# A change to a kernel

A Trainium2 kernel in Tile. Each change is traced through the code before it is run; then its result is given, and at the end why.

## The inputs

From the reference program:

~~~python
kernel_name = 'mk_adj_resnorm_d2_adj_64_d89787'
def setup_inputs(seed: int = 0):
    np.random.seed(seed)
    _w = jnp.asarray
    def _rec_inputs():
        import jax
        import jax.numpy as jnp
        _gk = jax.random.key(seed)
        x = -0.0002928 + 1 * jax.random.normal(jax.random.fold_in(_gk, 1), (8, 2048, 64), jnp.float32)
        _a = jax.random.bernoulli(jax.random.fold_in(_gk, 2), 0.00195312, (2048, 2048))
        _a = jnp.logical_or(_a, jnp.swapaxes(_a, -1, -2))
        _a = jnp.logical_or(_a, jnp.eye(2048, dtype=bool))
        _af = _a.astype(jnp.float32)
        _af = _af / jnp.maximum(_af.sum(-1, keepdims=True), 1.0)
        adj = _af
        return x, adj
    x, adj = _rec_inputs()
    def _L0_gnn_setup():
        import jax, jax.numpy as jnp
        import numpy as np
        key = jax.random.key(seed)
        ks = jax.random.split(key, 5)
        B, N, IN, OUT, K, D = (32, 2048, 64, 64, 3, 16)
        x = jax.random.normal(ks[0], (B, N, IN), dtype=jnp.float32)
        A = jax.random.uniform(ks[1], (N, N), dtype=jnp.float32)
        A = A / jnp.sum(A, axis=-1, keepdims=True)
        embedding = jax.random.normal(ks[2], (N, D), dtype=jnp.float32) * 0.3
        weight = jax.random.normal(ks[3], (D, K, IN, OUT), dtype=jnp.float32) * 0.1
        bias = jax.random.normal(ks[4], (D, OUT), dtype=jnp.float32) * 0.1
        return {'x': x, 'A': A, 'embedding': embedding, 'weight': weight, 'bias': bias}
    _L0_gnn_all = _L0_gnn_setup()
    _L0_gnn_in = {k: v for k, v in _L0_gnn_all.items() if k in ('embedding', 'weight', 'bias', )}
    del _L0_gnn_all
    def _L1_gnn_setup():
        import jax, jax.numpy as jnp
        import numpy as np
        B, N, IN_SIZE, K, OUT = (32, 2048, 64, 2, 64)
        NUM_MATRICES = 2 * K + 1
        key = jax.random.key(seed)
        k1, k2, k3, k4 = jax.random.split(key, 4)
        inputs_and_state = jax.random.normal(k1, (B, N, IN_SIZE), dtype=jnp.float32)
        support0 = jax.random.uniform(k2, (N, N), dtype=jnp.float32) / N
        support1 = jax.random.uniform(k3, (N, N), dtype=jnp.float32) / N
        fan_in, fan_out = (IN_SIZE * NUM_MATRICES, OUT)
        std = 1.414 * np.sqrt(2.0 / (fan_in + fan_out))
        weight = jax.random.normal(k4, (fan_in, fan_out), dtype=jnp.float32) * std
        bias = jnp.zeros((OUT,), dtype=jnp.float32)
        return {'inputs_and_state': inputs_and_state, 'support0': support0, 'support1': support1, 'weight': weight, 'bias': bias}
    _L1_gnn_all = _L1_gnn_setup()
    _L1_gnn_in = {k: v for k, v in _L1_gnn_all.items() if k in ('weight', 'bias', )}
    del _L1_gnn_all
    return {
        "x": x,
        "adj": adj,
        "L0_gnn_embedding": _L0_gnn_in["embedding"],
        "L0_gnn_weight": _L0_gnn_in["weight"],
        "L0_gnn_bias": _L0_gnn_in["bias"],
        "L1_gnn_weight": _L1_gnn_in["weight"],
        "L1_gnn_bias": _L1_gnn_in["bias"],
    }
~~~

## The kernel

This version passes the check below. Parts that the changes do not touch are left out, as marked.

~~~python
from contextlib import ExitStack
import concourse.bass as bass
import concourse.tile as tile
from concourse import mybir
from concourse.masks import make_identity
from concourse._compat import with_exitstack
F32 = mybir.dt.float32
F32R = mybir.dt.float32r
I32 = mybir.dt.int32
AF = mybir.ActivationFunctionType
ALU = mybir.AluOpType
AX = mybir.AxisListType
PSUM = bass.MemoryType.PSUM
P = 128
B, N, C = 8, 2048, 64
NT = N // P
D = 16
# ... lines 18 to 25 stand in the diff
    h, j = divmod(t, NT // 2)
    return adj[h, :, :, j * P : (j + 1) * P].rearrange("k m n -> m k n")
@with_exitstack
def pattern(
    ctx: ExitStack,
    tc: tile.TileContext,
    x: bass.AP,
    xT: bass.AP,
    adj: bass.AP,
    diag: bass.AP,
    rcols: bass.AP,
    bias: bass.AP,
    pack: bass.AP,
    w0: bass.AP,
    out: bass.AP,
    flag: bass.AP,
):
    nc = tc.nc
    def pool(stack, name, bufs, **kw):
        return stack.enter_context(tc.tile_pool(name=name, bufs=bufs, **kw))
    keep = pool(ctx, "fkeep", 1)
    work = pool(ctx, "fwork", 2)
# ... lines 48 to 56 stand in the diff
    work2 = pool(layer0, "fwork2", 2)
    def bank(name):
        return psum.tile([P, 2, 512], F32, tag="ps", name=name)
    z0 = [z0pool.tile([P, B * C], F32, tag=f"z0_{k}", name=f"z0_{k}") for k in range(NT)]
    z1 = keep.tile([P, NT, B * C], F32, tag="z1", name="z1")
    z2 = keep.tile([P, NT, B * C], F32, tag="z2", name="z2")
    z = [z0, [z1[:, t, :] for t in range(NT)], [z2[:, t, :] for t in range(NT)]]
    def bc(s, t):
# ... lines 65 to 75 stand in the diff
    ebias = const.tile([P, NT, C], F32, tag="ebias", name="ebias")
    w = [const.tile([P, D, C], F32, tag=f"w{k}", name=f"w{k}") for k in range(3)]
    v = const.tile([P, 3, C], F32, tag="v", name="v")
# ... lines 79 to 88 stand in the diff
        nc.vector.memset(idle, 0.0)
        for _ in range(WARM):
            nc.tensor.matmul(pb[0][:, 0, :], lhsT=idle[:, :P], rhs=idle[:, P:], start=True, stop=True)
        nc.vector.memset(eps, EPS)
        nc.vector.memset(part, 1.0 / C)
        make_identity(nc, ident)
        for j in range(4):
            for g in range(4):
                q = slice(32 * g, 32 * g + D)
                nc.tensor.matmul(
                    pb[g // 2][:, g % 2, j * C : (j + 1) * C], lhsT=eT[q, j * P : (j + 1) * P], rhs=b0_sb[q],
                    start=True, stop=True, tile_position=(32 * g, 0),
                )
        for h in range(2):
# ... lines 103 to 183 stand in the diff
                nc.tensor.transpose(pt[:, h, j * C : (j + 1) * C], src[q, 2 * j * C : 2 * (j + 1) * C], ident[q, q])
        tt = work2.tile([P, B // 2, P], F32, tag=tag, name=tag)
        nc.scalar.copy(
            tt.rearrange("p j (h n) -> p h j n", h=2), pt[:, :, : B // 2 * C].rearrange("p h (j n) -> p h j n", n=C)
        )
        return tt
    def wide(c):
# ... lines 191 to 197 stand in the diff
        nc.scalar.activation(sd, ss, AF.Sqrt, bias=eps, scale=1.0 / C)
        r0 = col("ln_r0")
        nc.vector.reciprocal(r0, sd)
        q = col("ln_q")
        nc.vector.scalar_tensor_tensor(q, r0, -0.5, r0, ALU.mult, ALU.mult)
        nc.vector.tensor_tensor(q, q, va, ALU.mult)
        r = col("ln_r")
        nc.vector.scalar_tensor_tensor(r, q, 1.5, r0, ALU.add, ALU.mult)
        return r
    def square_sums(src, to):
        sq = work.tile([P, B, C], F32, tag="ln_sq", name="sq")
        nc.scalar.activation(sq, src, AF.Square)
        nc.vector.tensor_reduce(to, sq, AX.X, ALU.add)
    def layernorm(src):
        s = work.tile([P, B], F32, tag="ln_s", name="s")
        nc.vector.tensor_reduce(s, src, AX.X, ALU.add)
        nc.vector.tensor_tensor(s, s, part, ALU.mult)
        xc = xcpool.tile([P, B, C], F32, tag="ln_xc", name="xc")
        nc.gpsimd.tensor_tensor(xc, src, wide(s), ALU.subtract)
        ss = work.tile([P, B], F32, tag="ln_ss", name="ss")
        square_sums(xc, ss)
        nc.gpsimd.tensor_tensor(xc, xc, wide(rsqrt(ss)), ALU.mult)
        return xc
    def store(t, r):
        got = xcpool.tile([P, B, C], F32, tag="ln_xc", name="got")
        nc.gpsimd.tensor_tensor(got, bc(2, t), wide(r), ALU.mult)
        nc.scalar.dma_start(out=out[t], in_=got)
    def mix0(t, tt, between):
        acc = work.tile([P, B, C], F32, tag="acc", name="acc")
        for g in range(2):
            part = acc[:, 4 * g : 4 * g + 4, :]
            nc.gpsimd.tensor_tensor(
                part.rearrange("p (j i) c -> p j i c", j=2),
                bc(0, t)[:, 4 * g : 4 * g + 4, :].rearrange("p (i j) c -> p j i c", j=2),
# ... lines 232 to 238 stand in the diff
                for i in range(2):
                    for k in range(3):
                        for j in range(2):
                            q = slice(j * C, (j + 1) * C)
                            nc.tensor.matmul(
                                pm[:, j, i], lhsT=tt[k][q, 2 * g + i, :], rhs=w[k][q, ds, :],
                                start=(k == 0), stop=(k == 2),
                            )
                for d in range(DG):
                    dd = dg * DG + d
                    nc.vector.scalar_tensor_tensor(
# ... lines 250 to 258 stand in the diff
                    nc.tensor.matmul(
                        pm[:, j, i * 3 * C : (i + 1) * 3 * C], lhsT=hT[q, 2 * g + i, :], rhs=v[q],
                        start=True, stop=True,
                    )
            got = pm[:, :, : 6 * C].rearrange("p j (i k c) -> p j i k c", i=2, k=3)
            bs = slice(4 * g, 4 * g + 4)
            for s in range(2):
                nc.scalar.copy(bc(s, t)[:, bs, :].rearrange("p (i j) c -> p j i c", j=2), got[:, :, :, 2 - s, :])
            nc.vector.tensor_tensor(
                bc(2, t)[:, bs, :].rearrange("p (i j) c -> p j i c", j=2), got[:, :, :, 0, :],
# ... lines 269 to 362 stand in the diff
            if t + 1 < NT:
                done["tt"] = operands(t + 1)
        new = t, mix0(t, tt, between)
        tt = done.get("tt")
# ... lines 367 to 417 stand in the diff
            for i in range(8):
                k = 8 * c + i
                add_block([a], s[:, i, :], hls[k], k == 0, k == NT - 1)
# ... lines 421 to 427 stand in the diff
            if t == 11:
                late_values["scales"] = rsqrt(sums.rearrange("p t b -> p (t b)"))
# ... lines 430 to 442 stand in the diff
@with_exitstack
def general(
    ctx: ExitStack,
    tc: tile.TileContext,
    x: bass.AP,
    adj: bass.AP,
    bias: bass.AP,
    pack: bass.AP,
    w0: bass.AP,
    out: bass.AP,
):
    nc = tc.nc
    const = ctx.enter_context(tc.tile_pool(name="const", bufs=1))
    zpool = ctx.enter_context(tc.tile_pool(name="z", bufs=1))
    work = ctx.enter_context(tc.tile_pool(name="work", bufs=2))
    apool = ctx.enter_context(tc.tile_pool(name="adj", bufs=SLOTS))
    ps_hop = ctx.enter_context(tc.tile_pool(name="ps_hop", bufs=2, space=PSUM))
    ps_tp = ctx.enter_context(tc.tile_pool(name="ps_tp", bufs=2, space=PSUM))
    ps_mix = ctx.enter_context(tc.tile_pool(name="ps_mix", bufs=2, space=PSUM))
    z = [zpool.tile([P, 2, B, C], F32, tag=f"z{t}", name=f"z{t}") for t in range(NT)]
    ident = const.tile([P, P], F32, tag="ident", name="ident")
    make_identity(nc, ident)
    emb_sb = const.tile([P, NT, D], F32, tag="emb", name="emb_sb")
    ebias = const.tile([P, NT, C], F32, tag="ebias", name="ebias")
    w = [const.tile([P, D, C], F32, tag=f"w{k}", name=f"w{k}") for k in range(3)]
    v = const.tile([P, 3, C], F32, tag="v", name="v")
    bias1 = const.tile([P, C], F32, tag="bias1", name="bias1")
    def load_constants():
        nc.gpsimd.dma_start(out=emb_sb, in_=pack[:, : NT * D].rearrange("p (t d) -> p t d", d=D))
        b0_sb = work.tile([D, C], F32, tag="ln_xc", name="b0_sb")
        nc.gpsimd.dma_start(out=b0_sb, in_=bias[0:D, N // 4 :])
        for g in range(4):
            eT = work.tile([D, N // 4], F32, tag="acc", name=f"eT{g}")
            nc.gpsimd.dma_start(out=eT, in_=bias[32 * g : 32 * g + D, : N // 4])
# ... lines 477 to 482 left out
        wl = work.tile([P, 5, C], F32, tag="ln_sq", name="wl")
        nc.gpsimd.dma_start(
            out=wl, in_=pack[:, NT * D + C :].rearrange("p (k o) -> p k o", k=5)
        )
        w24 = work.tile([P, C], F32, tag="x2", name="w24")
        nc.vector.tensor_add(w24, wl[:, 2, :], wl[:, 4, :])
        nc.vector.tensor_sub(v[:, 0, :], wl[:, 0, :], w24)
        for h in range(2):
            q = slice(h * C, (h + 1) * C)
            nc.vector.tensor_add(v[q, 0, :], v[q, 0, :], ident[q, q])
        nc.vector.tensor_add(v[:, 1, :], wl[:, 1, :], wl[:, 3, :])
        nc.vector.tensor_scalar_mul(v[:, 2, :], w24, 2.0)
        nc.gpsimd.dma_start(out=bias1, in_=pack[:, NT * D : NT * D + C])
    blocks = {}
    def load_block(t, tag):
        a = apool.tile([P, NT, P], F32, tag="a", name=f"a{t}_{tag}")
        nc.sync.dma_start(out=a, in_=rows(adj, t))
# ... lines 500 to 505 left out
    def hop(t, src, ks):
        ph = ps_hop.tile([P, B, C], F32, tag="hop", name="ph")
        for j, k in enumerate(ks):
            nc.tensor.matmul(ph, lhsT=blocks[t][:, k, :], rhs=src(k), start=(j == 0), stop=(j == NT - 1))
        return ph
    def first_sums(slabs):
        accs = [ps_hop.tile([P, B, C], F32, tag="hop", name="ph") for _ in range(2)]
        accs += [ps_tp.tile([P, B, C], F32, tag="tp", name="pt") for _ in range(2)]
        for _ in range(2):
            pm = ps_mix.tile([P, 2, B, C], F32, tag="mix", name="pm")
            accs += [pm[:, 0], pm[:, 1]]
        for k in range(NT):
            for t in range(FIRST):
                nc.tensor.matmul(
                    accs[t], lhsT=slabs[k][:, t, :], rhs=z[k][:, 0], start=(k == 0), stop=(k == NT - 1)
                )
        for t in range(FIRST):
            nc.scalar.copy(z[t][:, 1], accs[t])
    def transpose(src, tag):
        tt = work.tile([P, B // 2, P], F32, tag=tag, name=tag)
        pt = ps_tp.tile([P, B // 2, P], F32, tag="tp", name="pt")
        for j in range(B // 2):
            nc.tensor.transpose(pt[:, j, :], src[:, 2 * j : 2 * j + 2, :], ident)
        nc.scalar.copy(tt, pt)
        return tt
    def layernorm(src):
        def col(name):
            return work.tile([P, B], F32, tag=name, name=name)
        def wide(c):
            return c.unsqueeze(2).to_broadcast([P, B, C])
        s = col("ln_s")
        nc.vector.tensor_reduce(s, src, AX.X, ALU.add)
        nm = col("ln_nm")
        nc.vector.tensor_scalar_mul(nm, s, -1.0 / C)
        xc = work.tile([P, B, C], F32, tag="ln_xc", name="xc")
        nc.gpsimd.tensor_tensor(xc, src, wide(nm), ALU.add)
        sq = work.tile([P, B, C], F32, tag="ln_sq", name="sq")
        nc.scalar.activation(sq, xc, AF.Square)
        ss = col("ln_ss")
        nc.vector.tensor_reduce(ss, sq, AX.X, ALU.add)
        va = col("ln_v")
        nc.vector.tensor_scalar(va, ss, 1.0 / C, EPS, ALU.mult, ALU.add)
# ... lines 548 to 554 left out
        nc.vector.tensor_scalar(q, q, -0.5, 1.5, ALU.mult, ALU.add)
        r = col("ln_r")
        nc.vector.tensor_mul(r, r0, q)
        nc.gpsimd.tensor_tensor(xc, xc, wide(r), ALU.mult)
        return xc
    def mix0(t, tt):
        acc = work.tile([P, B, C], F32, tag="acc", name="acc")
        for g in range(2):
            part = acc[:, 4 * g : 4 * g + 4, :]
            nc.gpsimd.tensor_tensor(
                part.rearrange("p (j i) c -> p j i c", j=2),
                z[t][:, 0, 4 * g : 4 * g + 4, :].rearrange("p (i j) c -> p j i c", j=2),
                ebias[:, t : t + 1, :].unsqueeze(1).to_broadcast([P, 2, 2, C]), ALU.add,
            )
            for dg in range(D // DG):
                ds = slice(dg * DG, (dg + 1) * DG)
                pm = ps_mix.tile([P, 2, 2, DG, C], F32, tag="mix", name="pm")
                for i in range(2):
                    for k in range(3):
                        for j in range(2):
                            q = slice(j * C, (j + 1) * C)
                            nc.tensor.matmul(
                                pm[:, j, i], lhsT=tt[k][q, 2 * g + i, :], rhs=w[k][q, ds, :],
                                start=(k == 0), stop=(k == 2),
                            )
                for d in range(DG):
# ... lines 581 to 585 left out
    def project(t, h, u):
        hT = transpose(h, "hT")
        for g in range(2):
            pm = ps_mix.tile([P, 2, 512], F32, tag="mix", name="pu")
            for i in range(2):
                for j in range(2):
                    q = slice(j * C, (j + 1) * C)
                    nc.tensor.matmul(
                        pm[:, j, i * 3 * C : (i + 1) * 3 * C], lhsT=hT[q, 2 * g + i, :], rhs=v[q],
                        start=True, stop=True,
                    )
            got = pm[:, :, : 6 * C].rearrange("p j (i k c) -> p j i k c", i=2, k=3)
            bs = slice(4 * g, 4 * g + 4)
            for k in range(2):
                nc.scalar.copy(u[t][:, k, bs, :].rearrange("p (i j) c -> p j i c", j=2), got[:, :, :, 2 - k, :])
            nc.vector.tensor_tensor(
                z[t][:, 0, bs, :].rearrange("p (i j) c -> p j i c", j=2), got[:, :, :, 0, :],
                bias1.unsqueeze(1).unsqueeze(1).to_broadcast([P, 2, 2, C]), ALU.add,
            )
    ks = list(range(NT))
    with tc.tile_pool(name="slab", bufs=1) as spool:
        slabs = []
        for k in range(NT):
            nc.scalar.dma_start(out=z[k][:, 0], in_=x[k])
            slabs.append(spool.tile([P, FIRST, P], F32, tag=f"s{k}", name=f"s{k}"))
# ... lines 611 to 623 left out
    ks = order
    order = next_order(order)
    behind = mixed = None
    for i, t in enumerate(order):
# ... lines 628 to 636 left out
        if behind is not None:
            mixed = bt, mix0(bt, tt)
# ... lines 639 to 643 left out
    ks = order
# ... lines 645 to 649 left out
    ks = order
    order = next_order(order)
    for i, t in enumerate(order):
        ph = hop(t, lambda k: z[k][:, 1], ks)
        acc = work.tile([P, B, C], F32, tag="acc", name="acc")
# ... lines 655 to 657 left out
def gnn_kernel(tc, x, xT, adj, diag, rcols, bias, pack, w0, out):
    nc = tc.nc
    with tc.tile_pool(name="flag", bufs=1) as fpool:
        flag = fpool.tile([1, 1], I32, tag="flag", name="flag")
        odd = pattern(tc, x, xT, adj, diag, rcols, bias, pack, w0, out, flag)
        with tc.If(odd > 0):
            general(tc, x, adj, bias, pack, w0, out)
def kernel(x, adj, L0_gnn_embedding, L0_gnn_weight, L0_gnn_bias, L1_gnn_weight, L1_gnn_bias):
# ... lines 666 to 670 left out
    def spread(a):
        to = _np.zeros((4, 32, a.shape[2]), a.dtype)
# ... lines 673 to 676 left out
    x, adj, emb = _np.asarray(x), _np.asarray(adj), _np.asarray(L0_gnn_embedding)
# ... lines 678 to 697 left out
    args = [nc.dram_tensor(k, a.shape, mybir.dt.from_np(a.dtype), kind="ExternalInput").ap() for k, a in arrays.items()]
    args.append(nc.dram_tensor("out_0", (NT, P, B, C), F32, kind="ExternalOutput").ap())
# ... lines 700 to 702 left out
    got = r.results[0]["out_0"]
    got = got.reshape(NT, P, 2, 2, 2, C).transpose(2, 4, 3, 0, 1, 5)
    return lay(got.reshape(B, N, C))
~~~

## The check

Each version is built for the chip and then run in the instruction-level simulator with its race detector on. The run must end, and the outputs must be finite and agree with the reference within bounds. A version can fail by a data race, a semaphore race, a deadlock, NaN or inf, wrong values, a read of memory that it has not written, or a refusal by the build. The simulator fills memory that was never written with NaN and refuses most reads of bytes that still belong to an earlier tile. Tile gives a tile its slot at its first write; tiles of one tag take their slots in the order in which the code first writes them, while other ready work may be reordered; a deadlock over slots is found when the kernel is built.

## Change 1, to the kernel above

~~~diff
--- before.py
+++ after.py
@@ -18,8 +18,8 @@
 DG = 4
 EPS = 1e-5
 FIRST = 8
-HL = 3
-RAW = 6
+HL = 8
+RAW = 5
 WARM = 7
 SLOTS = 3
 def rows(adj, t):
@@ -48,9 +48,11 @@
     xcpool = pool(ctx, "fxc", 4)
     rawp = pool(ctx, "fraw", RAW)
     spool = pool(ctx, "fs", 4)
+    rowpool = pool(ctx, "frow", 1, side="right")
+    scratch = pool(ctx, "fdram", 1, space=bass.MemoryType.DRAM)
     psum = pool(ctx, "fps", 4, space=PSUM)
     hops = ctx.enter_context(ExitStack())
-    hpool = pool(hops, "fhl", HL, side="right")
+    hpool = pool(ctx, "fhl", HL, side="right")
     z0pool = pool(hops, "fz0", 1, side="right")
     layer0 = ctx.enter_context(ExitStack())
     const = pool(layer0, "fconst", 1)
@@ -65,11 +67,11 @@
         return z[s][t].rearrange("p (b c) -> p b c", c=C)
     rcol = keep.tile([P, NT], F32, tag="rcol", name="rcol")
     equal = keep.tile([P, 2 * NT], F32, tag="equal", name="equal")
-    nonzero = keep.tile([P, 3 * NT], F32, tag="nonzero", name="nonzero")
+    nonzero = keep.tile([P, 2 * NT], F32, tag="nonzero", name="nonzero")
     eps = keep.tile([P, 1], F32, tag="eps", name="eps")
     part = keep.tile([P, B], F32, tag="part", name="part")
-    rrow = const.tile([P, N], F32, tag="rrow", name="rrow")
-    ident = const.tile([P, P], F32, tag="ident", name="ident")
+    rrow = rowpool.tile([P, N], F32, tag="rrow", name="rrow")
+    ident = keep.tile([P, P], F32, tag="ident", name="ident")
     pack_sb = const.tile([P, NT * D + C], F32, tag="pack", name="pack_sb")
     emb_sb = pack_sb[:, : NT * D].rearrange("p (t d) -> p t d", d=D)
     bias1 = pack_sb[:, NT * D :]
@@ -79,10 +81,15 @@
     def load(q, to, src):
         return tc.keep_in_program_order(q.dma_start(out=to, in_=src))
     late_copies = []
+    in_order = []
+    def ordered(ins):
+        if in_order:
+            tc.keep_in_program_order(ins)
     def first_constants():
         load(nc.scalar, z[0][0], x[0].rearrange("n b c -> n (b c)"))
         bias_sb = rawp.tile([P, N // 4 + C], F32, tag="raw", name="bias_sb")
         load(nc.scalar, bias_sb, bias)
+        load(nc.scalar, rcol, rcols)
         eT, b0_sb = bias_sb[:, : N // 4], bias_sb[:, N // 4 :]
         pb = [bank("pb") for _ in range(2)]
         idle = spool.tile([P, 5 * P], mybir.dt.bfloat16, tag="s", name="idle")
@@ -103,81 +110,81 @@
             to = ebias[:, 8 * h : 8 * h + 8, :].rearrange("p (g t) c -> p g (t c)", g=2)
             late_copies.append((to, pb[h][:, :, : 4 * C]))
     wl = work2.tile([P, 5, C], F32, tag="t0", name="wl")
-    loads = [(rcol, rcols), (pack_sb, pack[:, : NT * D + C])]
-    loads += [(wl.rearrange("p k o -> p (k o)"), pack[:, NT * D + C :]), (rrow, diag.to_broadcast([P, N]))]
+    loads = [(pack_sb, pack[:, : NT * D + C]), (wl.rearrange("p k o -> p (k o)"), pack[:, NT * D + C :])]
     loads += [(w[k].rearrange("p d o -> p (d o)"), w0[k]) for k in range(3)]
+    loads += [(rrow, diag.to_broadcast([P, N]))]
     def work_out_weights():
-        nc.vector.tensor_sub(w[0], w[0], w[2])
-        nc.vector.tensor_scalar_mul(w[2], w[2], 2.0)
+        ordered(nc.vector.tensor_sub(w[0], w[0], w[2]))
+        ordered(nc.vector.tensor_scalar_mul(w[2], w[2], 2.0))
         w24 = work2.tile([P, C], F32, tag="w24", name="w24")
-        nc.vector.tensor_add(w24, wl[:, 2, :], wl[:, 4, :])
-        nc.vector.tensor_sub(v[:, 0, :], wl[:, 0, :], w24)
+        ordered(nc.vector.tensor_add(w24, wl[:, 2, :], wl[:, 4, :]))
+        ordered(nc.vector.tensor_sub(v[:, 0, :], wl[:, 0, :], w24))
         for h in range(2):
             q = slice(h * C, (h + 1) * C)
-            nc.vector.tensor_add(v[q, 0, :], v[q, 0, :], ident[q, q])
-        nc.vector.tensor_add(v[:, 1, :], wl[:, 1, :], wl[:, 3, :])
-        nc.vector.tensor_scalar_mul(v[:, 2, :], w24, 2.0)
+            ordered(nc.vector.tensor_add(v[q, 0, :], v[q, 0, :], ident[q, q]))
+        ordered(nc.vector.tensor_add(v[:, 1, :], wl[:, 1, :], wl[:, 3, :]))
+        ordered(nc.vector.tensor_scalar_mul(v[:, 2, :], w24, 2.0))
         mean = work2.tile([P, 4], F32, tag="mean", name="mean")
-        nc.vector.tensor_reduce(mean[:, :3], v, AX.X, ALU.add)
-        nc.vector.tensor_reduce(mean[:, 3:], bias1, AX.X, ALU.add)
-        nc.vector.tensor_scalar_mul(mean, mean, 1.0 / C)
-        nc.vector.tensor_tensor(v, v, mean[:, :3].unsqueeze(2).to_broadcast([P, 3, C]), ALU.subtract)
-        nc.vector.tensor_tensor(bias1, bias1, mean[:, 3:].to_broadcast([P, C]), ALU.subtract)
-    in_order = []
-    def vector(ins):
-        if in_order:
-            tc.keep_in_program_order(ins)
-    def load_slab(k, n0, width):
-        raw = rawp.tile([P, width], F32, tag="raw", name="raw")
+        ordered(nc.vector.tensor_reduce(mean[:, :3], v, AX.X, ALU.add))
+        ordered(nc.vector.tensor_reduce(mean[:, 3:], bias1, AX.X, ALU.add))
+        ordered(nc.vector.tensor_scalar_mul(mean, mean, 1.0 / C))
+        ordered(nc.vector.tensor_tensor(v, v, mean[:, :3].unsqueeze(2).to_broadcast([P, 3, C]), ALU.subtract))
+        ordered(nc.vector.tensor_tensor(bias1, bias1, mean[:, 3:].to_broadcast([P, C]), ALU.subtract))
+    def load_slab(src, shape):
+        raw = rawp.tile(shape, F32, tag="raw", name="raw")
+        load(nc.sync, raw, src)
+        return raw
+    def slab(k, n0, width):
         h, j = divmod(n0, N // 2)
-        tc.keep_in_program_order(nc.sync.dma_start(out=raw, in_=adj[h, k, :, j : j + width]))
-        return raw
+        return load_slab(adj[h, k, :, j : j + width], [P, width])
     def places(raw):
         s = spool.tile(list(raw.shape), F32R, tag="s", name="s")
-        vector(nc.vector.tensor_scalar(s, raw, 0.0, None, ALU.not_equal))
+        ordered(nc.vector.tensor_scalar(s, raw, 0.0, None, ALU.not_equal))
         return s
-    def places_equal(raw, n0, count):
-        s = spool.tile(list(raw.shape), F32R, tag="s", name="s")
-        nc.vector.scalar_tensor_tensor(
-            s, raw, 0.0, rrow[:, n0 : n0 + raw.shape[1]], ALU.add, ALU.is_equal, accum_out=count
+    def test(k, h):
+        raw = slab(k, h * HALF, HALF)
+        r, count = rrow[:, h * HALF : (h + 1) * HALF], equal[:, h * NT + k : h * NT + k + 1]
+        return lambda: ordered(
+            nc.vector.scalar_tensor_tensor(raw, raw, 0.0, r, ALU.add, ALU.is_equal, accum_out=count)
         )
-        return s
-    def places_counted(raw, count):
-        s = spool.tile(list(raw.shape), F32R, tag="s", name="s")
-        nc.vector.tensor_scalar(s, raw, 0.0, 0.0, ALU.not_equal, ALU.add, accum_out=count)
-        return s
-    def halves(src, pool=hpool, tag="hl"):
-        hl = pool.tile([P, 2, B * C], F32R, tag=tag, name="hl")
-        nc.scalar.copy(hl[:, 0], src)
-        vector(nc.vector.tensor_tensor(hl[:, 1], src, hl[:, 0], ALU.subtract))
-        return hl
+    def halves(src, to):
+        ordered(nc.scalar.copy(to[0], src))
+        ordered(nc.vector.tensor_tensor(to[1], src, to[0], ALU.subtract))
+        return to
     def add_block(accs, s, hl, first, last):
         for i, a in enumerate(accs):
             for h in range(2):
                 nc.tensor.matmul(
-                    a, lhsT=s[:, i * P : (i + 1) * P], rhs=hl[:, h],
+                    a, lhsT=s[:, i * P : (i + 1) * P], rhs=hl[h],
                     start=(first and h == 0), stop=(last and h == 1),
                 )
-    def run(steps, ahead=2):
-        got = {}
-        for i in range(-ahead, len(steps)):
-            if i + ahead < len(steps):
-                got[i + ahead] = steps[i + ahead][0]()
+    todo = []
+    def run(steps, ahead=2, far=4):
+        features, got = {}, {}
+        for i in range(-far, len(steps)):
+            if i + far < len(steps):
+                features[i + far] = steps[i + far][0]()
+            if 0 <= i + ahead < len(steps):
+                got[i + ahead] = steps[i + ahead][1]()
             if i >= 0:
-                steps[i][1](*got.pop(i))
+                steps[i][2](got.pop(i), features.pop(i))
+                for _ in range(2):
+                    if todo:
+                        todo.pop(0)()
                 yield
     def banks(n):
         pairs = [bank("acc") for _ in range(n // 2)]
         return [p[:, i] for p in pairs for i in range(2)]
-    def evict(s, t, a, on_act):
+    def evict(to, t, a, on_act):
+        r = rcol[:, t : t + 1]
         if on_act:
-            got = work.tile([P, B * C], F32, tag="acc", name="got")
-            nc.scalar.activation(got, a, AF.Copy, scale=rcol[:, t : t + 1])
-            nc.gpsimd.tensor_tensor(z[s][t], z[s][t], got, ALU.add)
+            got = xcpool.tile(list(a.shape), F32, tag="ln_xc", name="got")
+            ordered(nc.scalar.activation(got, a, AF.Copy, scale=r))
+            ordered(nc.gpsimd.tensor_tensor(to, to, got, ALU.add))
         else:
-            nc.vector.scalar_tensor_tensor(z[s][t], a, rcol[:, t : t + 1], z[s][t], ALU.mult, ALU.add)
-    def transpose(src, tag):
-        pt = bank("pt")
+            ordered(nc.vector.scalar_tensor_tensor(to, a, r, to, ALU.mult, ALU.add))
+    def transpose(src, tag, pt=None):
+        pt = bank("pt") if pt is None else pt
         for j in range(B // 2):
             for h in range(2):
                 q = slice(h * C, (h + 1) * C)
@@ -191,7 +198,7 @@
         return c.unsqueeze(2).to_broadcast([P, B, C])
     def rsqrt(ss):
         def col(name):
-            return work.tile(list(ss.shape), F32, tag=f"{name}{ss.shape[1]}", name=name)
+            return (work if ss.shape[1] == B else keep).tile(list(ss.shape), F32, tag=f"{name}{ss.shape[1]}", name=name)
         va = col("ln_v")
         nc.vector.scalar_tensor_tensor(va, ss, 1.0 / C, eps.to_broadcast(list(ss.shape)), ALU.mult, ALU.add)
         sd = col("ln_sd")
@@ -232,7 +239,7 @@
                 ebias[:, t : t + 1, :].unsqueeze(1).to_broadcast([P, 2, 2, C]), ALU.add,
             )
             for dg in range(D // DG):
-                if g == 1 and dg == 2:
+                if g == 1 and dg == D // DG - 1:
                     between()
                 ds = slice(dg * DG, (dg + 1) * DG)
                 pm = bank("pm").rearrange("p j (i d c) -> p j i d c", i=2, d=DG)
@@ -250,9 +257,9 @@
                         part, pm[:, :, :, d, :].rearrange("p j i c -> p (j i) c"), emb_sb[:, t, dd : dd + 1], part, ALU.mult, ALU.add
                     )
         return layernorm(acc)
-    def project(t, hT):
+    def project(t, hT, pus=None):
         for g in range(2):
-            pm = bank("pu")
+            pm = bank("pu") if pus is None else pus[g]
             for i in range(2):
                 for j in range(2):
                     q = slice(j * C, (j + 1) * C)
@@ -269,94 +276,198 @@
                 bias1.unsqueeze(1).unsqueeze(1).to_broadcast([P, 2, 2, C]), ALU.add,
             )
     HALF = N // 2
+    Q = N // 4
+    BC = B * C // 2
+    KK = NT // 2
     first_constants()
-    def hop_x(g, k):
+    sums_of = scratch.tile([KK, 2, P, 4, Q], F32, tag="sums", name="sums_of")
+    S1, S2, S4, S3 = range(4)
+    couple = []
+    def put_together(g, kk):
+        x0, x1 = couple
+        couple.clear()
+        to = z2[:, 4 * (kk % 4) : 4 * (kk % 4) + 4, :]
+        for i, (a, b, op) in enumerate((
+            (x0[:, 1], x1[:, 1], ALU.add), (to[:, S1], x0[:, 0], ALU.subtract),
+            (x1[:, 0], to[:, S2], ALU.subtract), (x0[:, 0], x0[:, 1], ALU.subtract),
+        )):
+            ordered(nc.vector.tensor_tensor(to[:, i], a, b, op))
+        ordered(nc.gpsimd.dma_start(out=sums_of[kk, g], in_=to))
+    def hop_x(g, kk, j):
+        k = kk + KK * j
+        def features():
+            if g == 0 and k > 0:
+                load(nc.sync, z[0][k], x[k].rearrange("n b c -> n (b c)"))
         def operands():
+            hl = [hpool.tile([P, B * C], F32R, tag="hl", name="hl") for _ in range(2)]
             if g == 0 and k == 0:
-                raws = [load_slab(0, j * HALF // 2, HALF // 2) for j in range(2)]
-                hl = halves(z[0][0])
-                in_order.append(True)
-                ss = [places(raw) for raw in raws]
+                s = spool.tile([P, 2, Q], F32R, tag="s", name="s")
+                raws = [load_slab(adj[h, 0, :, :Q], [P, Q]) for h in range(2)]
+                halves(z[0][0], hl)
+                for h in range(2):
+                    ordered(nc.vector.tensor_scalar(s[:, h], raws[h], 0.0, None, ALU.not_equal))
                 for to, src in late_copies:
-                    vector(nc.vector.tensor_copy(to, src))
-                in_order.clear()
-                return ss, hl
-            if g == 0:
-                load(nc.sync, z[0][k], x[k].rearrange("n b c -> n (b c)"))
-            raw = load_slab(k, g * HALF, HALF)
-            if (g or k >= 8) and loads:
-                load(nc.sync, *loads.pop(0))
-            return [places(raw)], halves(z[0][k])
-        def use(ss, hl):
-            if k == 0:
+                    ordered(nc.vector.tensor_copy(to, src))
+                return s, hl
+            raw = load_slab(adj[:, k, :, g * Q : (g + 1) * Q].rearrange("h m n -> m h n"), [P, 2, Q])
+            return places(raw), halves(z[0][k], hl)
+        def use(got, _):
+            s, hl = got
+            if kk == 0 and j == 0:
                 accs[:] = banks(8)
-            n = 8 // len(ss)
-            for j, s in enumerate(ss):
-                add_block(accs[n * j : n * (j + 1)], s, hl, k == 0, k == NT - 1)
-            if k == NT - 1:
+            last = kk == KK - 1 and j == 1
+            add_block(accs, s.rearrange("p h n -> p (h n)"), hl, kk == 0 and j == 0, last)
+            if last:
                 for i, a in enumerate(accs):
-                    t = 8 * g + i
+                    t = 4 * g + i if i < 4 else 4 * g + i + 4
                     if i % 2:
-                        nc.vector.tensor_scalar_mul(z[1][t], a, rcol[:, t : t + 1])
+                        ordered(nc.vector.tensor_scalar_mul(z[1][t], a, rcol[:, t : t + 1]))
                     else:
-                        nc.scalar.activation(z[1][t], a, AF.Copy, scale=rcol[:, t : t + 1])
-                if g == 1:
+                        ordered(nc.scalar.activation(z[1][t], a, AF.Copy, scale=rcol[:, t : t + 1]))
+            seen = work.tile([P, 2, Q], mybir.dt.bfloat16, tag="ln_sq", name="seen")
+            i = g * NT + k
+            ordered(nc.scalar.activation(seen, s, AF.Copy, accum_out=nonzero[:, i : i + 1]))
+            couple.append(s)
+            if j == 1:
+                put_together(g, kk)
+        return features, operands, use
+    M1, M6, M7, M5, M3, M2, M4 = PRODUCTS = (
+        ((0, 0), "B11", None), (S2, "T2", None), (S3, "T3", None), (S1, "T1", (1, 1)),
+        (S4, "B22", (0, 1)), ((0, 1), "B21", (0, 0)), ((1, 1), "T4", (1, 0)),
+    )
+    def seven_products(s, to, done, first=None):
+        sums, kept = [], {}
+        def sum_of_y(kk, name):
+            def quarter(half, b):
+                return z[s][kk + KK * (half - 1)][:, (b - 1) * BC : b * BC]
+            def add(to, a, b, op):
+                ordered(nc.vector.tensor_tensor(to, a, b, op))
+                return to
+            if name[0] == "B":
+                return quarter(int(name[1]), int(name[2]))
+            if name == "T2":
+                if kk % 2 == 0:
+                    tag = "acc" if kk < KK // 2 else "ln_sq"
+                    kept[kk // 2] = work.tile([P, 2, BC], F32, tag=tag, name="t2")
+                y = kept[kk // 2][:, kk % 2]
+                return add(y, add(y, quarter(2, 2), quarter(1, 2), ALU.subtract), quarter(1, 1), ALU.add)
+            y = xcpool.tile([P, BC], F32, tag="ln_xc", name="y")
+            if name == "T4":
+                return add(y, kept[kk // 2][:, kk % 2], quarter(2, 1), ALU.subtract)
+            a, b = (quarter(1, 2), quarter(1, 1)) if name == "T1" else (quarter(2, 2), quarter(1, 2))
+            return add(y, a, b, ALU.subtract)
+        def step(p, kk):
+            which, name, finished = PRODUCTS[p]
+            def features():
+                if first is not None and (p, kk) == (1, 2):
+                    first(*sums[1])
+                hl = hpool.tile([P, 2, BC], F32R, tag="hl", name="hl")
+                return halves(sum_of_y(kk, name), [hl[:, 0], hl[:, 1]])
+            def operands():
+                if isinstance(which, tuple):
+                    S = places(slab(kk + KK * which[1], which[0] * HALF, HALF))
+                else:
+                    S = spool.tile([P, 2, Q], F32, tag="s", name="s")
+                    load(nc.sync, S, sums_of[kk, :, :, which, :].rearrange("g m n -> m g n"))
+                    S = S.rearrange("p g n -> p (g n)").bitcast(F32R)
+                if s == 1 and loads:
+                    load(nc.sync, *loads.pop(0))
+                return S
+            def use(S, hl):
+                if p == 0 and kk == 0:
+                    sums.extend([bank("accT") for _ in range(2)] for _ in range(2))
+                acc = sums[p % 2]
+                for i in range(2):
+                    for h in range(2):
+                        for c in range(2):
+                            nc.tensor.matmul(
+                                acc[i][:, c], lhsT=hl[h][:, i * P : (i + 1) * P], rhs=S[:, c * 512 : (c + 1) * 512],
+                                start=(kk == 0 and h == 0), stop=(kk == KK - 1 and h == 1),
+                            )
+                if kk < KK - 1:
+                    return
+                for i in range(2):
+                    for c in range(2):
+                        todo.append(lambda i=i, c=c: put(acc[i][:, c], i, c))
+                while p == 6 and todo:
+                    todo.pop(0)()
+                if finished is not None:
+                    todo.extend([lambda: None, lambda: None])
+                    done(*finished, acc)
+                if s == 1 and p == 4:
                     work_out_weights()
-        return operands, use
-    def hop_z1(g, k):
-        def operands():
-            i = g * NT + k
-            return places_equal(load_slab(k, g * HALF, HALF), g * HALF, equal[:, i : i + 1]), halves(z[1][k])
-        def use(s, hl):
-            if k == 0:
-                accs[:] = [bank("accT") for _ in range(B // 2)]
-            for i in range(B // 2):
-                for h in range(2):
-                    for c in range(2):
-                        nc.tensor.matmul(
-                            accs[i][:, c], lhsT=hl[:, h, i * P : (i + 1) * P], rhs=s[:, c * 512 : (c + 1) * 512],
-                            start=(k == 0 and h == 0), stop=(k == NT - 1 and h == 1),
-                        )
-            if k == NT - 1:
-                for i in range(B // 2):
-                    for c in range(2):
-                        n0, t0 = g * HALF + c * 512, 8 * g + 4 * c
-                        to = z2[:, t0 : t0 + 4, i * P : (i + 1) * P]
-                        r = rrow[:, n0 : n0 + 512].rearrange("p (t n) -> p t n", n=P)
-                        got = accs[i][:, c].rearrange("p (t n) -> p t n", n=P)
-                        if c == 0:
-                            nc.vector.tensor_tensor(to, got, r, ALU.mult)
-                        else:
-                            nc.scalar.copy(to, got)
-                            nc.gpsimd.tensor_tensor(to, to, r, ALU.mult)
-        return operands, use
+            def put(src, i, c):
+                src = src.rearrange("p (t n) -> p t n", n=P)
+                def add(where, first, op=ALU.add):
+                    ordered(nc.vector.tensor_tensor(to(*where, i, c), to(*first, i, c), src, op))
+                product = PRODUCTS[p]
+                if product is M1:
+                    ordered(nc.scalar.copy(to(0, 0, i, c), src))
+                elif product is M6:
+                    add((0, 1), (0, 0))
+                elif product is M7:
+                    add((1, 0), (0, 1))
+                elif product is M5:
+                    add((1, 1), (1, 0))
+                    add((0, 1), (0, 1))
+                else:
+                    add(finished, finished, ALU.subtract if product is M4 else ALU.add)
+            return features, operands, use
+        return [step(p, kk) for p in range(7) for kk in range(KK)]
+    def to_z2(a, b, i, c):
+        return z2[:, 8 * a + 4 * c : 8 * a + 4 * c + 4, (2 * b + i) * P : (2 * b + i + 1) * P]
+    def times_r(a, b, i, c):
+        n0 = a * HALF + c * 512
+        r = rrow[:, n0 : n0 + 512].rearrange("p (t n) -> p t n", n=P)
+        ordered(nc.gpsimd.tensor_tensor(to_z2(a, b, i, c), to_z2(a, b, i, c), r, ALU.mult))
+    def done_z2(a, b, acc):
+        for c in range(2):
+            for i in range(2):
+                todo.append(lambda i=i, c=c: times_r(a, b, i, c))
     accs = []
-    for _ in run([hop(g, k) for hop in (hop_x, hop_z1) for g in range(2) for k in range(NT)]):
+    in_order.append(True)
+    steps = [hop_x(g, kk, j) for g in range(2) for kk in range(KK) for j in range(2)]
+    for _ in run(steps + seven_products(1, to_z2, done_z2)):
         pass
+    while todo:
+        todo.pop(0)()
+    in_order.clear()
+    for _ in range(2):
+        bank("skip")
     def operands(t):
         xt = work2.tile([P, B // 2, P], F32, tag="t0", name="xt")
         nc.gpsimd.dma_start(out=xt, in_=xT[t])
         return [xt, transpose(z[1][t], "t1"), z[2][t].rearrange("p (j n) -> p j n", n=P)]
-    def hop_h(g, first, n, k):
-        def operands():
-            if g == 0 and k == NT - 1:
-                project(mixed[0], transpose(mixed[1].rearrange("p b c -> p (b c)"), "hT"))
-                layer0.close()
-            i = g * NT + k
-            return places_counted(load_slab(k, first * P, n * P), nonzero[:, i : i + 1]), halves(z[0][k])
-        def use(s, hl):
-            if k == 0:
-                accs[:] = banks(n)
-            add_block(accs, s, hl, k == 0, k == NT - 1)
-            if k == NT - 1:
-                for i, a in enumerate(accs):
-                    evict(1, first + i, a, i % 2)
-        return operands, use
-    third = run([hop_h(g, first, n, k) for g, (first, n) in enumerate(((0, 4), (8, 8), (4, 4))) for k in range(NT)])
+    zT, tpool = {}, ExitStack()
+    def first_of_h(x0, x1):
+        project(mixed[0], transpose(mixed[1].rearrange("p b c -> p (b c)"), "hT", x0), (x1, x0))
+        layer0.close()
+        in_order.append(True)
+        t_pool = pool(tpool, "fzT", 1, reuse_waits="tile")
+        for a in range(2):
+            for c in range(2):
+                zT[a, c] = t_pool.tile([P, 4, B * C], F32, tag=f"zT{a}{c}", name="zT")
+    def to_zT(a, b, i, c):
+        return zT[a, c][:, :, (2 * b + i) * P : (2 * b + i + 1) * P]
+    def done_zT(a, b, acc):
+        def back(i, c):
+            bank = acc[i][:, c].rearrange("p (u n) -> p u n", u=2)
+            for u in range(2):
+                t = 4 * i + 2 * c + u
+                for j in range(2):
+                    src = zT[a, t // 4][:, t % 4, (2 * b + j) * P : (2 * b + j + 1) * P]
+                    nc.tensor.transpose(bank[:, u, j * P : (j + 1) * P], src, ident)
+            for u in range(2):
+                t = 8 * a + 4 * i + 2 * c + u
+                evict(z[1][t][:, b * BC : (b + 1) * BC], t, bank[:, u], c)
+        for i in range(2):
+            for c in range(2):
+                todo.append(lambda i=i, c=c: back(i, c))
     mixed = None
     tt = operands(0)
     for t in range(NT):
         done = {}
+        test(t // 2, t % 2)()
         def between():
             if mixed is not None:
                 done["hT"] = transpose(mixed[1].rearrange("p b c -> p (b c)"), "hT")
@@ -367,51 +478,83 @@
         if mixed is not None:
             project(mixed[0], done["hT"])
         mixed = new
-    for _ in third:
-        pass
-    hops.close()
     def count(name, src):
         c = work.tile([P, 1], F32, tag=name, name=name)
-        nc.vector.tensor_reduce(c, src, AX.X, ALU.add)
+        tc.keep_in_program_order(nc.vector.tensor_reduce(c, src, AX.X, ALU.add))
         return c
     def check():
         zeros = work.tile([P, NT], F32, tag="zeros", name="zeros")
-        nc.vector.tensor_scalar(zeros, rcol, 0.0, None, ALU.is_equal)
+        tc.keep_in_program_order(nc.vector.tensor_scalar(zeros, rcol, 0.0, None, ALU.is_equal))
         bad = work.tile([P, 1], F32, tag="bad", name="bad")
-        nc.vector.tensor_tensor(bad, count("n_nz", nonzero), count("n_eq", equal), ALU.not_equal)
-        nc.vector.tensor_add(bad, bad, count("n_0", zeros))
+        tc.keep_in_program_order(nc.vector.tensor_tensor(bad, count("n_nz", nonzero), count("n_eq", equal), ALU.not_equal))
+        tc.keep_in_program_order(nc.vector.tensor_add(bad, bad, count("n_0", zeros)))
         ones = work.tile([P, 1], F32, tag="ones", name="ones")
-        nc.vector.memset(ones, 1.0)
+        tc.keep_in_program_order(nc.vector.memset(ones, 1.0))
         pf = bank("pf")
         nc.tensor.matmul(pf[0:1, 0, 0:1], lhsT=bad, rhs=ones, start=True, stop=True)
-        nc.vector.tensor_scalar(flag, pf[0:1, 0, 0:1], 0.0, None, ALU.is_gt)
+        tc.keep_in_program_order(nc.vector.tensor_scalar(flag, pf[0:1, 0, 0:1], 0.0, None, ALU.is_gt))
+    def load_flag():
         loaded, (odd,) = nc.values_load_multi_w_load_instructions(flag[0:1, 0:1], min_val=0, max_val=1)
         for load in loaded:
             behind.enter_context(tc.issue_after(load.ins))
         return odd
-    late = pool(ctx, "flate", 1, reuse_waits="tile")
-    ks = [0, 1, 2, 3, 8, 9, 10, 11, 12, 13, 14, 15, 4, 5, 6, 7]
+    EARLY = 8
+    late = []
+    ks = list(range(NT))
     hls = {}
     sums = keep.tile([P, 8, B], F32, tag="sums", name="sums")
     late_values = {}
     def hop_g(k):
+        tests = []
+        def features():
+            if k == 0:
+                hops.close()
+            if k == EARLY:
+                tpool.close()
+            if k in (0, EARLY):
+                side = dict(side="right") if k == 0 else {}
+                late.append(pool(ctx, f"flate{k}", 1, reuse_waits="tile", **side))
+            hl = late[-1].tile([P, 2, B * C], F32R, tag=f"hl{k}", name="hl")
+            hls[k] = halves(z[1][k], [hl[:, 0], hl[:, 1]])
+            return hls[k]
         def operands():
-            hls[k] = halves(z[1][k], late, f"hl{k}")
-            return places(load_slab(k, 0, HALF)), hls[k]
+            s = places(slab(k, 0, HALF))
+            if k > 0:
+                tests.append(test(KK + (k - 1) // 2, (k - 1) % 2))
+            if k == NT - 1:
+                tests.append(test(NT - 1, 1))
+            return s
         def use(s, hl):
-            if k == ks[0]:
-                accs[:] = banks(8)
-            add_block(accs, s, hl, k == ks[0], k == ks[-1])
-            if k == ks[-1]:
+            if k == 0:
+                bank("skip"), bank("skip")
+                accs[:] = banks(4)
+                add_block(accs, s, hl, True, False)
+                waiting.append((s[:, 4 * P :], hl, True, False))
+                return
+            add_block(accs[:4], s, hl, False, k == NT - 1)
+            if k == 1:
+                while todo:
+                    todo.pop(0)()
+                accs.extend(banks(4))
+                add_block(accs[4:], *waiting.pop())
+            add_block(accs[4:], s[:, 4 * P :], hl, False, k == NT - 1)
+            todo.extend(tests)
+            if k == NT - 1:
                 for t, a in enumerate(accs):
-                    evict(2, t, a, t % 2)
-        return operands, use
+                    evict(z[2][t], t, a, t % 2)
+                while todo:
+                    todo.pop(0)()
+        return features, operands, use
+    waiting = []
     def hop_tile(t, c):
         def operands():
+            in_order.clear()
             raw = rawp.tile([P, 8, P], F32, tag="raw", name="raw")
             tc.keep_in_program_order(nc.sync.dma_start(out=raw, in_=rows(adj, t)[:, 8 * c : 8 * c + 8, :]))
-            return (places(raw),)
-        def use(s):
+            return places(raw)
+        def features():
+            pass
+        def use(s, _):
             if c == 0:
                 late_values["acc"] = bank("a")[:, 0]
             a = late_values["acc"]
@@ -421,7 +564,9 @@
             if c == 0:
                 return
             if t == 9:
-                late_values["odd"] = check()
+                check()
+            if t == 10:
+                late_values["odd"] = load_flag()
             for o in (2 * t - 16, 2 * t - 15):
                 if o < 8:
                     square_sums(bc(2, o), sums[:, o, :])
@@ -430,13 +575,14 @@
             if t >= 12:
                 for o in (2 * t - 24, 2 * t - 23):
                     store(o, late_values["scales"][:, o * B : (o + 1) * B])
-            evict(2, t, a, False)
+            evict(z[2][t], t, a, False)
             ss = work.tile([P, B], F32, tag="ln_ss", name="ss")
             square_sums(bc(2, t), ss)
             store(t, rsqrt(ss))
-        return operands, use
+        return features, operands, use
     behind = ExitStack()
-    for _ in run([hop_g(k) for k in ks] + [hop_tile(t, c) for t in range(8, NT) for c in range(2)]):
+    third = seven_products(0, to_zT, done_zT, first_of_h)
+    for _ in run(third + [hop_g(k) for k in ks] + [hop_tile(t, c) for t in range(8, NT) for c in range(2)]):
         pass
     behind.close()
     return late_values["odd"]
~~~

### Trace

1. Hunks in order.
- HL 3→8, RAW 6→5. New right pool `frow` and DRAM pool `fdram`; `fhl` moves to `ctx`.
- `nonzero` shrinks to 2*NT; `rrow` and `ident` move pools; `rcol` loads early; `loads` is reordered.
- `ordered` replaces `vector`. `halves` writes into given tiles. `run` gains a `features` stage 4 ahead and a `todo` list.
- `hop_x` now covers both halves at one quarter and stores four block sums through z2 to `sums_of`.
- `seven_products` replaces `hop_z1` and `hop_h`, with `zT`, `first_of_h`, `back`.
- `test` counts equality separately; `hop_g` splits its late pools and banks; the check and flag load are split.

2. Algebra of the sums. In `put_together`, x0 is source half 0, x1 source half 1, and the second index is the destination half. Entry 0 is A21+A22=S1, entry 1 S1-A11=S2, entry 2 A12-S2=S4, entry 3 A11-A21=S3. `S1, S2, S4, S3 = range(4)` agrees. T1=B12-B11, T2=B22-B12+B11, T3=B22-B12, T4=T2-B21. `put` gives (0,1)=M1+M6, (1,0)=that+M7, (1,1)=(1,0)+M5, (0,1)+=M5 then +M3, (0,0)+=M2, (1,0)-=M4. This is the seven-product identity, and each target is read before it is overwritten. The sums are integers from -2 to 2.

3. Indices. `hop_x` acc i=0..3 gives t=4g+i and i=4..7 gives 4g+8..4g+11, so all 16 tiles are covered. `sums_of[kk, g]` is [P,4,512], as is `to`. Its reload is [P,2,512], with g the quarter inside the half. Product outputs are [128,512], one bank each, and `to_z2` gives [P,4,128]. These match.

4. Run trips. Steps 0-31 are `hop_x`, 32-87 products. At i=31 features for step 35 read z1 tile 3, written at g=0's end (use 15). At i=32 features for step 36 read z1 tile 4, written at use 31, already issued. Good.

5. Slots of "hl" (8). `hop_x` takes two per step: three steps live, six. Mixed stretch at i=29: steps 29, 30, 31 hold two each, 32 and 33 one each: 8. Step 28's two are freed by use 28. It fits exactly.

6. Slots of "s" (4). At j=1, `couple` holds i-1, with i, i+1, i+2: four. `put_together` then clears two. In `hop_g`, `waiting` keeps s of k=0 while k=3 is prepared: 0, 1, 2, 3 = four, freed in use of k=1. Closed.

7. Slots of "raw" (5). `hop_g` holds test slabs of k and k+1, then a slab and a test slab: four. At k=15: 13 and 14 pending, one slab, two tests: five. One test is popped per step, and the k=15 flush empties the list. The sync DMA waits only on Vector work placed earlier in order.

8. Work tags. T2 occupies both "acc" slots (kk 0-3) and both "ln_sq" slots (kk 4-7) until T4. Does anything else claim them meanwhile? `seen` ended at use 31; `evict` now uses `xcpool`; `square_sums` comes only in `hop_tile`. `mix0(15)` is issued before the third run, so its acc can be released. `mixed[1]` sits in `xcpool`, four slots. No cycle.

9. PSUM of the third run. At use 0 `sums` takes all four pairs. `first_of_h` runs in features of (1,2), step 10, at i=6, with `sums` filled. It uses x0, x1, x0, and p=1 restarts these banks at step 8. zT exists before the first `put` at step 7.
z0 tile 15 is written here. p=0 reads z0 tiles 0-7 only; T2 at kk=7 reads it in features of step 15, later.

10. `back` timing. p=3 ends at step 31: puts at 31 and 32, blanks at 33, transposes at 34 and 35. The next user of sums[1] starts at 40. p=5 ends at 47, with backs at 50 and 51. Features of `hop_g(0)`, step 56, run at i=52, so z1 tile 0 is final (its other half came from p=4). p=6 ends at 55; its backs come after use 56 and in use 57. `hop_g(8)` features run at i=60. `back` overwrites acc[i][:, c] only after all four puts read the pairs.

11. Deadlock question: at use 56 `accs` needs two pairs while sums[0] still awaits its `back`. sums[1] has had its last access, so two slots are free. The other two pairs are asked for at k=1, after `while todo`. The two `bank("skip")` tiles are never written, so by first-write slotting they claim nothing. If slots turn strictly in a ring, the skips must count; the printed lines do not decide that. With any free slot taken, there is no cycle.

12. Space, bytes per partition.
- fkeep: z1+z2 65536, others about 2432 (ident 512, five 64-wide columns 1280, sums 256, small ones) = 67968.
- flag 32; fwork 9088; fxc 8192; fraw 20480; fs 16384; frow 8192; fhl 16384; z0 32768. Total 179488.
- fconst 18432 (pack 1280, ebias 4096, w 12288, v 768); fwork2 12864. Total 210784, against about 208 KiB usable per the Trainium skill's SBUF page.
- After `layer0.close()`, zT adds 32768: 212256, still under by about 600.
- Late pools: eight 4096 tiles replace z0 on the right and eight replace zT on the left. Fits, narrowly.

13. Closing pools. `hops.close()` at i=52 follows every z0 feature read and removes the top right pool. `tpool.close()` at i=60 follows the last `back`. `rrow` and `ident` survive `layer0.close()` through their new pools; `bias1` is last read in `first_of_h` before it.

14. Loads and checks. Six `loads` go out in the first six product operands. rrow arrives before `times_r` at p=3; weights before `work_out_weights` at p=4. `test` covers k=0..7 in the mixing loop, k=8..15 in `hop_g`: 32 columns. `nonzero` fills g*NT+k: 32. `check` at t=9 comes after all of them.

15. Legality. `put` and `evict` read one PSUM operand on Vector or Scalar; GpSimd touches SBUF only. Casting is absent from the sync DMAs: S is F32 both sides, then bitcast to F32R. Whether the builder wants an F32R producer is not settled by the Trainium skill; the values are small integers, so rounding cannot change them.

16. Weighing. No certain fault was found. Riskiest are the bitcast of S, the margin of about 600 bytes, and the banks at `hop_g(0)`, closed by `while todo` at k=1 and the free sums[1] pairs. The riskiest new access, z1 tile 0 in features of step 56, is closed by the backs at steps 50 and 51. The forecast is that it passes.

Verdict before the run: it passes the check (chance of passing: 69 in 100).

### Result

The version passed the check. It also gave the right result on a Trainium2 chip.

## Why change 1 passed

A near version deadlocked:

~~~text
DeadlockException: Deadlock detected!
Tile got_5867 (needed by I-5868, InstActivation from kernel.py::182) is waiting for a slot of tag 'acc' of pool 'fwork' (bufs=2); all of that tag's slots are held by t2_5346, t2_5414.
Tile raw_6026 (needed by I-6027, InstDMACopy from kernel.py::82) is waiting for a slot of tag 'raw' (without tag= or offset=, a tile's tag is its name) of pool 'fraw' (bufs=5); all of that tag's slots are held by raw_5931, raw_5946, raw_5963, raw_5980, raw_5995.
If the tiles on a line above must be live at the same time, raise bufs= for their tag or give some of them another tag.
  line 846, in kernel: with tile.TileContext(nc) as tc:
~~~

From that version to this one:

~~~diff
--- before.py
+++ after.py
@@ -179,5 +179,5 @@
         r = rcol[:, t : t + 1]
         if on_act:
-            got = work.tile(list(a.shape), F32, tag="acc", name="got")
+            got = xcpool.tile(list(a.shape), F32, tag="ln_xc", name="got")
             ordered(nc.scalar.activation(got, a, AF.Copy, scale=r))
             ordered(nc.gpsimd.tensor_tensor(to, to, got, ALU.add))
@@ -481,17 +481,17 @@
     def count(name, src):
         c = work.tile([P, 1], F32, tag=name, name=name)
-        nc.vector.tensor_reduce(c, src, AX.X, ALU.add)
+        tc.keep_in_program_order(nc.vector.tensor_reduce(c, src, AX.X, ALU.add))
         return c
     def check():
         zeros = work.tile([P, NT], F32, tag="zeros", name="zeros")
-        nc.vector.tensor_scalar(zeros, rcol, 0.0, None, ALU.is_equal)
+        tc.keep_in_program_order(nc.vector.tensor_scalar(zeros, rcol, 0.0, None, ALU.is_equal))
         bad = work.tile([P, 1], F32, tag="bad", name="bad")
-        nc.vector.tensor_tensor(bad, count("n_nz", nonzero), count("n_eq", equal), ALU.not_equal)
-        nc.vector.tensor_add(bad, bad, count("n_0", zeros))
+        tc.keep_in_program_order(nc.vector.tensor_tensor(bad, count("n_nz", nonzero), count("n_eq", equal), ALU.not_equal))
+        tc.keep_in_program_order(nc.vector.tensor_add(bad, bad, count("n_0", zeros)))
         ones = work.tile([P, 1], F32, tag="ones", name="ones")
-        nc.vector.memset(ones, 1.0)
+        tc.keep_in_program_order(nc.vector.memset(ones, 1.0))
         pf = bank("pf")
         nc.tensor.matmul(pf[0:1, 0, 0:1], lhsT=bad, rhs=ones, start=True, stop=True)
-        nc.vector.tensor_scalar(flag, pf[0:1, 0, 0:1], 0.0, None, ALU.is_gt)
+        tc.keep_in_program_order(nc.vector.tensor_scalar(flag, pf[0:1, 0, 0:1], 0.0, None, ALU.is_gt))
     def load_flag():
         loaded, (odd,) = nc.values_load_multi_w_load_instructions(flag[0:1, 0:1], min_val=0, max_val=1)
~~~

The tightest spot is tag "acc" of `fwork`, with two slots. For `kk` 0 to 3, T2 keeps two tiles there (`kept[kk // 2]`), and they are read again only by T4, the last product. T4's features begin ten steps after the first `back`: p=3 ends at step 31, its four `back` calls are popped at 34 and 35, while T4's first features run at i=44. `evict` with `on_act` set needs a buffer in between.

This version takes it from `xcpool.tile(..., tag="ln_xc")`, four slots whose other users in this stretch, the `y` tiles, are read by `halves` and then free.

The near version took it from tag "acc". Its message names that: `got_5867`, for an InstActivation, waits for "acc" slots held by `t2_5346` and `t2_5414`. Since `ordered` keeps the Scalar and Vector work in program order, T4 stands behind that Activation, so the slots cannot be released. The wait of `raw_6026` is likely the same blockage seen from the loads: five raw slots whose readers, `places`, stand behind it.

The deciding rule, that a tile waits until a slot of its tag is free, comes from the message. The `keep_in_program_order` calls that this version adds in `count` and `check` answer nothing that the near version's message names.

The trace in hindsight. The forecast was right. Step 8 decided it: it saw T2 holding both "acc" slots until T4 and closed it with "`evict` now uses `xcpool`", though the last step ranked other places as riskiest.

Step 8 is false in "`square_sums` comes only in `hop_tile`": `layernorm` calls it too, in the mixing loop, before the third run.

Step 9 is false in "At use 0 `sums` takes all four pairs": slots are given at first write, and use 0 writes only `sums[0]`, two pairs; `first_of_h` first writes `sums[1]`.

The result settles the doubts on the F32R bitcast, the narrow SBUF margin and the skipped banks. Step 11's ring alternative was a guess.

To carry over. When a tile is kept across many steps for a late reader, list every later first write in the same tag before that reader, helper buffers such as `got` included, and count them against the pool's slots.
